# A change to a kernel

A Trainium2 kernel in raw Bass. Each change is traced through the code before it is run; then its result is given, and at the end why.

## The inputs

From the reference program:

~~~python
kernel_name = 'mk_gnn_resnorm_d2_gnn_r8_31c97c'
~~~

The reference program's inputs, by name, type and shape:

~~~text
x: float32 [12500, 64]
src: int32 [400000]
dst: int32 [400000]
edge_attr_64: float32 [400000, 64]
L0_gnn_u: float32 [16, 64]
L0_gnn_W1: float32 [128, 64]
L0_gnn_b1: float32 [64]
L0_gnn_g1: float32 [64]
L0_gnn_be1: float32 [64]
L0_gnn_W2: float32 [128, 64]
L0_gnn_b2: float32 [64]
L0_gnn_g2: float32 [64]
L0_gnn_be2: float32 [64]
L1_gnn_W: float32 [64, 64]
L1_gnn_b: float32 [64]
L1_gnn_eps: float32 []
~~~

## The kernel

This version passes the check below. Parts that the changes do not touch are left out, as marked.

~~~python
import concourse.bass as bass
from concourse import mybir
from contextlib import ExitStack
class Chain:
    def __init__(self, engine, sem, base=0):
        self.engine, self.sem, self.base, self.n = engine, sem, base, 0
    def link(self, instruction):
        self.n += 1
        instruction.then_inc(self.sem, 1)
        self.engine.wait_ge(self.sem, self.base + self.n)
def reuse(engine, sem, n):
    if not (isinstance(n, int) and n == 0):
        engine.wait_ge(sem, n)
def at(k, each, offset):
    return k * each + offset
def wait_at(engine, sem, k, each, offset):
    if not isinstance(k, int) or k * each + offset > 0:
        engine.wait_ge(sem, k * each + offset)
# ... lines 19 to 25 left out
def gnn_kernel(nc, x, src, dst, edge, W1, b1, g1, be1, W2, b2, g2, be2, W3, b3, eps1, out):
    fp32 = mybir.dt.float32
    int32 = mybir.dt.int32
# ... lines 29 to 32 left out
    ds = bass.ds
    P = 128
    NODES, D = x.shape
    EDGES = edge.shape[0]
    EPS = 1e-5
    TG = 5
    EG = TG * P
    S = 5
    G = EDGES // EG
    SB = G // S
    WIN = 48
    NW = -(-NODES // WIN)
    HC = TG * D
    NP = 125
    NT = NODES // NP
# ... lines 48 to 52 left out
    TABLE_POOL = 3 * NODES // 4
    BODY = 4 * S
    BODIES = G // BODY
    PAIRS = G // 2
    assert EDGES == G * EG and G == SB * S and SB <= P and NODES == NP * NT and NT == PIECES * PT
    edge_v = edge.rearrange("(g p j) c -> g p j c", p=P, j=TG)
    src_v = src.rearrange("(sb n) -> sb n", sb=SB)
    dst_v = dst.rearrange("(sb n) -> sb n", sb=SB)
# ... lines 61 to 63 left out
    h_dram = nc.dram_tensor("h_scratch", (G, D, EG), fp32, kind="Internal").ap()
    x1_dram = nc.dram_tensor("x1_scratch", (NODES, D), fp32, kind="Internal").ap()
    counts_dram = nc.dram_tensor("counts_scratch", (NODES,), fp32, kind="Internal").ap()
    shares_dram = nc.dram_tensor("shares_scratch", (NODES,), fp32, kind="Internal").ap()
    x1_v = x1_dram.rearrange("(p t) c -> p (t c)", p=NP)
    def col(v):
        return v.rearrange("(a b) -> a b", b=1)
    ctx = ExitStack()
    with ctx:
        def sb(where, name, shape, dt=fp32):
            return where.enter_context(nc.sbuf_tensor(name, shape, dt))
        in_use = []
        def sem(name):
            in_use.append(nc.alloc_semaphore(name))
            return in_use[-1]
# ... lines 79 to 84 left out
        steps = ctx.enter_context(nc.semaphore("steps"))
        def carry_wait(engine):
            engine.sem_inc(steps, 1)
        gathered_x = [ctx.enter_context(nc.semaphore(f"gathered_x{s}")) for s in range(2 * S)]
        gathered_x1 = [ctx.enter_context(nc.semaphore(f"gathered_x1{s}")) for s in range(2 * S)]
        gathered_general = ctx.enter_context(nc.semaphore("gathered_general"))
        table = sb(ctx, "table", [P, NODES + WIN])
        x_nodes = sb(ctx, "x_nodes", [NP, NT * D])
        src_idx = sb(ctx, "src_idx", [P, (SB + 1) * S * TG], int32)
        rel5 = sb(ctx, "rel5", [P, G, TG])
        base_all = sb(ctx, "base_all", [P, G])
        base_row = sb(ctx, "base_row", [1, SB, 8], int32)
        idx_ring = sb(ctx, "idx_ring", [P, S, TG], int32)
        ident = sb(ctx, "ident", [P, P])
        halves = sb(ctx, "halves", [P, P])
        window = sb(ctx, "window", [P, WIN])
        flag = sb(ctx, "flag", [1, 1], int32)
        W1_sb = sb(ctx, "W1_sb", [2 * D, D])
        W2_sb = sb(ctx, "W2_sb", [2 * D, D])
        W3T = sb(ctx, "W3T", [2 * D, D])
        b1c = sb(ctx, "b1c", [P, 1])
        g1c = sb(ctx, "g1c", [P, 1])
        be1c = sb(ctx, "be1c", [P, 1])
        b2c = sb(ctx, "b2c", [D, 1])
        g2c = sb(ctx, "g2c", [D, 1])
        be2c = sb(ctx, "be2c", [D, 1])
        b3row = sb(ctx, "b3row", [NP, D])
        eps1c = sb(ctx, "eps1c", [P, 1])
        eps_c = sb(ctx, "eps_c", [P, 1])
        scale_col = sb(ctx, "scale_col", [P, 1])
        shift_col = sb(ctx, "shift_col", [P, 1])
        scale2 = sb(ctx, "scale2", [D, 1])
        shift2 = sb(ctx, "shift2", [D, 1])
        epsP = sb(ctx, "epsP", [P, 1])
        PS = ctx.enter_context(nc.psum_tensor("PS", [P, 8, 512], fp32))
# ... lines 120 to 123 left out
        table_bytes = table[0:D, 0:NODES].bitcast(mybir.dt.uint8)
        x3 = x_nodes[:, :].rearrange("p (t c) -> p t c", c=D)
        table_t = table[:, 0:NODES].rearrange("f (p t) -> f t p", t=NT)
        idx_flat = idx_ring[:, :, :].rearrange("p s j -> p (s j)")
        EVERY = S
        PERIODS = BODY // EVERY
# ... lines 130 to 141 stand in the diff
            _, columns = nc.values_load_multi_w_load_instructions(
                copied_at[row:row + 1, ds(at(k, 1, 0), 1), step * STEP:(step + 1) * STEP].rearrange("o a n -> o (a n)"),
                [kind], min_val=TABLE_AT, max_val=TABLE_AT + WORD * (NODES - 1),
                skip_runtime_bounds_check_because="src holds numbers of nodes")
            for n, column in enumerate(columns):
                last = copy(to[:, T % 2, step * STEP + n:step * STEP + n + 1].bitcast(mybir.dt.uint8),
# ... lines 148 to 153 stand in the diff
            return nc.vector.tensor_copy(to, of)
        def outside(dve, chain, cur, rel, base, parts):
            one = cur[:, 1, :]
            chain.link(nc.vector.tensor_scalar(cur[:, 0, :], rel, 0.0, None, ALU.is_lt))
            chain.link(nc.vector.tensor_scalar(one, rel, float(WIN - 1), None, ALU.is_gt))
# ... lines 159 to 163 left out
        pair_regs = [[nc.vector.alloc_register(f"window_reg_{two}_{s}") for s in range(S)] for two in range(2)]
        def pair_windows(dve, two):
            return [dve.snap(reg, min_val=0, max_val=NODES - 1) for reg in pair_regs[two]]
        def load_pair_windows(dve, i, two):
            dve.load(pair_regs[two], base_row[0:1, ds(i, 1), 0:S].rearrange("o a q -> o (a q)"))
            return pair_windows(dve, two)
        def all_bodies(engine, body):
            body(0, BODY)
            with engine.Fori(1, BODIES) as k:
                body(k, BODY)
            body(BODIES, G - BODIES * BODY)
        def load_windows(dve, i):
            dve.load(window_regs, base_row[0:1, ds(i, 1), 0:S].rearrange("o a q -> o (a q)"))
        def windows_of_turn(dve):
            return [dve.snap(reg, min_val=0, max_val=NODES - 1) for reg in window_regs]
        def index_tiles(rows):
            return rows[:, :].bitcast(fp32).rearrange("sb (q p j) -> sb q j p", q=S, j=TG)
        def turn_indices(pe, n, q, tiles, put):
            for j in range(TG):
                to = banks(2 * (n % 2), 2, P, TG * P)[:, j * P:j * P + SB]
                last = nc.tensor.transpose(to, tiles[:, q, j, :], ident[0:SB, 0:SB])
            last.then_inc(put, 1)
        def take_indices(n, q, to):
            put = banks(2 * (n % 2), 2, P, TG * P).rearrange("p (j c) -> p j c", j=TG)
            return nc.vector.tensor_copy(to.rearrange("p (sb q j) -> p q j sb", q=S, j=TG)[:, q, :, :],
                                         put[:, :, 0:SB])
        s_x = sem("s_x")
        s_w = sem("s_w")
        s_dst = sem("s_dst")
        s_first = sem("s_first")
        WEIGHTS = 15
# ... lines 195 to 203 stand in the diff
            with ExitStack() as prep:
                src_rows = sb(prep, "src_rows", [SB, S * EG], int32)
                iota_i = sb(prep, "iota_i", [P, WIN], int32)
                s_src = sem("s_src")
                s_zero = sem("s_zero")
# ... lines 209 to 213 left out
                pieces_taken = sem("pieces_taken")
                with nc.Block() as block:
                    @block.sync
                    def _(sp):
                        sp.dma_start(src_rows[:, :], src_v).then_inc(s_src, 16)
# ... lines 219 to 225 stand in the diff
                        for to, of in ((W3_sb[:, 0, :], W3), (W3_sb[:, 1, :], W3), (W1_sb[:, :], W1),
                                       (b1c[0:D, :], col(b1)), (b1c[D:P, :], col(b1)),
                                       (g1c[0:D, :], col(g1)), (g1c[D:P, :], col(g1)),
                                       (be1c[0:D, :], col(be1)), (be1c[D:P, :], col(be1)),
                                       (W2_sb[:, :], W2), (b2c[:, :], col(b2)), (g2c[:, :], col(g2)),
                                       (be2c[:, :], col(be2)), (b3row[:, :], b3.partition_broadcast(NP)),
                                       (eps_c[:, :], eps1.partition_broadcast(P))):
                            act.dma_start(to, of).then_inc(s_w, 16)
                    @block.gpsimd
                    def _(pool):
                        nc.gpsimd.memset(ident[:, :], 0.0).then_inc(s_zero, 1)
                        pool.wait_ge(s_zero, 1)
                        nc.gpsimd.affine_select(out=ident[:, :], in_=ident[:, :], compare_op=ALU.not_equal,
# ... lines 239 to 243 left out
                        nc.gpsimd.memset(src_idx[:, G * TG:], 0)
# ... lines 245 to 250 left out
                    def _(pe):
                        pe.wait_ge(s_ident, 1)
                        for q in range(S):
# ... lines 254 to 256 left out
                            turn_indices(pe, q, q, index_tiles(src_rows), pieces_put)
                    @block.vector
                    def _(dve):
                        nc.vector.memset(table[:, TABLE_POOL:], 0.0)
                        dve.wait_ge(s_src, 16)
                        for q in range(S):
                            part = src_rows[:, q * EG:(q + 1) * EG]
                            nc.vector.tensor_copy(part.bitcast(fp32), part).then_inc(src_float, 1)
                        dve.wait_ge(src_float, S)
# ... lines 266 to 271 stand in the diff
                            take_indices(q, q, src_idx[:, 0:G * TG]).then_inc(pieces_taken, 1)
                        dve.wait_ge(pieces_taken, S)
                        nc.vector.tensor_copy(idx_flat, src_idx[:, 0:S * TG])
            most = sb(here, "most", [P, 1])
            least = sb(here, "least", [P, 1])
            bad = sb(here, "bad", [P, 1])
            flag_f = sb(here, "flag_f", [1, 1])
            RING = 2 * S
            Z = sb(here, "Z", [P, RING, TG, 2 * D])
            ZT = sb(here, "ZT", [P, 2, EG])
            h_ring = sb(here, "h_ring", [P, 5, EG])
            stats = sb(here, "stats", [P, G * 6])
# ... lines 284 to 287 left out
            ones_bf = sb(here, "ones_bf", [P, D], bf16)
            hot = sb(here, "hot_a", [P, 5, 2, TG, WIN], bf16)
            rows_dve = sb(here, "a_rows_by_dve", [D, 2, P])
            rows_act = sb(here, "a_rows_by_act", [D, 2, P])
            hot_out = sb(here, "hot_outside", [P, TG, WIN], bf16)
# ... lines 293 to 298 stand in the diff
            x_ready = sem("a_x_ready")
            sums_zeroed = sem("sums_zeroed")
            counts_done = sem("counts_done")
            ga_hot_ready = sem("ga_hot_ready")
            ga_summed = sem("ga_summed")
# ... lines 304 to 306 left out
            def by_engine(k, s):
                return s % EVERY == COPIED_SLOT % EVERY and not (isinstance(k, int) and k * BODY + s < A_COPIED_SLOT)
            def copied_count(k, s):
                return at(k, PERIODS, (s - COPIED_SLOT % EVERY) // EVERY - (PERIODS - 1))
            def chunks_of(k, s):
                if not (isinstance(k, int) and k == 0):
# ... lines 313 to 320 left out
            def copies_in_turn(k, s):
                return EVERY * (PERIODS - 1) <= s if isinstance(k, int) and k == 0 else k is not BODIES
# ... lines 323 to 334 left out
            e_loaded = [sem(f"e_loaded{r}") for r in range(RING)]
            gathered = gathered_x
# ... lines 337 to 349 left out
            with nc.Block() as block:
                @block.sync
                def _(sp):
                    def body(k, slots):
                        for s in range(slots):
                            if isinstance(k, int) and k == 0 and s == RING:
                                sp.wait_ge(copied_at_stored, 16)
                                for row in range(2):
# ... lines 358 to 365 stand in the diff
                    sp.wait_ge(sums_zeroed, 1)
                @block.gpsimd
                def _(pool):
                    for g in range(G):
                        r = g % RING
                        if g >= RING:
                            pool.wait_ge(rows_done, g + 1 - RING)
# ... lines 373 to 378 stand in the diff
                                out=Z[:, r, j, 0:D], out_offset=None, in_=x,
                                in_offset=bass.IndirectOffsetOnAxis(ap=src_idx[:, n:n + 1], axis=0)
                            ).then_inc(gathered[r], 16)
                    pool.wait_ge(counts_out, 16)
                    nc.gpsimd.memset(table[D:P, :], 0.0).then_inc(sums_zeroed, 1)
                @block.tensor
                def _(pe):
                    pe.wait_ge(dst_float, 1)
                    for q in range(S):
                        if q >= 2:
                            pe.wait_ge(dst_taken, q - 1)
                        turn_indices(pe, q, q, index_tiles(dst_rows), dst_put)
                    pe.wait_ge(first_float, 1)
                    for c in range(0, G, 512):
                        n = min(512, G - c)
                        last = nc.tensor.matmul(PS[:, 4 + c // 512, 0:n], ones_row[:, :],
                                                base_f[0:1, c:c + n], start=True, stop=True)
                    last.then_inc(base_put, 1)
                    pe.wait_ge(s_w, 16 * WEIGHTS)
                    nc.tensor.transpose(PS[:, 6, 0:D], W3_sb[:, :, :].rearrange("o a i -> o (a i)"),
                                        ident[0:D, 0:D]).then_inc(w3_put, 1)
# ... lines 400 to 403 left out
                    def turn_rows(k, s):
                        r = s % RING
                        wait_at(pe, zt_taken, k, BODY, s - 1)
                        pe.wait_ge(e_loaded[r], at(k, 32, 16 * (s // RING) + 16))
                        put = banks(2 * (s % 2), 2, P, EG)
                        for c in chunks_of(k, s - 2):
                            pe.wait_ge(x_ready, 2 * (c + 1))
                        own = (BY_DVE, BY_ACT) if by_engine(k, s) else ()
                        for j, copied, rows in ((BY_DVE, dve_copied, rows_dve), (BY_ACT, act_copied, rows_act)):
                            if j in own:
                                pe.wait_ge(copied, copied_count(k, s))
                                nc.tensor.matmul(put[D:P, j * P:(j + 1) * P], Z[:, r, j, D:2 * D], ident[:, :],
# ... lines 416 to 427 stand in the diff
                            g = k * BODY + s
                            return sum(48 if c >= A_COPIED_SLOT else 16 * TG for c in range(g % RING, g + 1, RING))
                        return at(k, 2 * 48, 48 * (s // RING + 1) + 2 * (16 * TG - 48))
                    def turn_x(k, s):
                        if chunks_of(k, s):
                            pe.wait_ge(s_x, 16)
                            pe.wait_ge(zt_taken, s + 1)
                        for c in chunks_of(k, s):
                            for u in range(2):
                                last = nc.tensor.transpose(PS[:, x_bank(c), u * NP:(u + 1) * NP],
                                                           x_nodes[:, (4 * c + 2 * u) * D:(4 * c + 2 * u + 2) * D],
                                                           ident[0:NP, 0:NP])
                            last.then_inc(x_put, 1)
                    def dense(k, s, alone):
                        q, ab = s // 2, s % 2
                        bank = 4 + 2 * (q % 2)
                        pe.wait_ge(zt_taken, at(k, BODY, s + 1))
# ... lines 445 to 452 left out
                        pe.wait_ge(hot_ready, at(k, BODY, s + 1))
# ... lines 454 to 465 left out
                    pe.wait_ge(count_added, G)
                    pe.wait_ge(h_ready, PAIRS + 1)
                    with pe.If(pe.value_load(flag[0:1, 0:1], min_val=0, max_val=1) > 0):
                        pe.sem_inc(ga_summed, 1)
                        with pe.Fori(0, G) as g:
# ... lines 471 to 486 left out
                def _(act):
                    def store(k, q):
                        act.wait_ge(h_ready, at(k, 10, q + 1))
                        act.dma_start(h_dram[ds(at(k, BODY, 2 * q), 2)].rearrange("g f c -> (g f) c"),
                                      h_ring[:, q % 5, :]).then_inc(h_stored[q % 5], 16)
                    def body(k, slots):
                        for s in range(slots):
                            act.wait_ge(rows_done, at(k, BODY, s + 1))
                            wait_at(act, dense_done, k, BODY, s - 1)
                            act.activation(ZT[:, s % 2, :], banks(2 * (s % 2), 2, P, EG), ACT.Copy).then_inc(zt_taken, 1)
                            if s % 2 == 1 and not (isinstance(k, int) and k == 0 and s == 1):
# ... lines 498 to 502 left out
                            if slots == BODY and s % EVERY < P // STEP and copies_in_turn(k, s):
                                if isinstance(k, int) and s == EVERY * (PERIODS - 1):
                                    act.wait_ge(x_ready, 2 * CHUNKS)
                                    act.wait_ge(copied_at_loaded, 32)
                                copy_rows(act, mybir.EngineType.Activation, 1, k, s // EVERY, s % EVERY, by_act, rows_act,
                                          act_copied)
                    all_bodies(act, body)
                    store(BODIES, 1)
                    act.wait_ge(h_ready, PAIRS + 1)
                    act.dma_start(h_dram[G - 1], h_ring[0:D, 2, :]).then_inc(h_stored[2], 16)
# ... lines 513 to 517 left out
                def _(dve):
# ... lines 519 to 523 left out
                    nc.vector.tensor_copy(base_row[:, :, 0:S], base_in[:, :].rearrange("o (sb q) -> o sb q", q=S))
                    nc.vector.tensor_copy(base_f[:, :], base_in[:, :]).then_inc(first_float, 1)
# ... lines 526 to 530 left out
                    chain.link(nc.vector.tensor_copy(base_all[:, :], banks(4, 2, P, G)))
                    chain.link(nc.vector.tensor_tensor(
                        rel5[:, :, :], rel5[:, :, :],
                        base_all[:, :].unsqueeze(2).to_broadcast([P, G, TG]), ALU.subtract))
# ... lines 535 to 540 left out
                    for c in (0, D):
                        last = nc.vector.tensor_tensor(halves[:, c:c + D], ident[:, 0:D], ident[:, D:P], ALU.add)
# ... lines 543 to 550 left out
                    def one_hot(k, s):
                        wait_at(dve, dense_done, k, BODY, s + 1 - 10)
                        nc.vector.tensor_tensor(
                            hot[:, s // 2 % 5, s % 2, :, :], window[:, :].unsqueeze(1).to_broadcast([P, TG, WIN]),
# ... lines 555 to 560 left out
                    def copy_steps(k, q):
                        steps = P // STEP * PERIODS
                        for n in range(q * steps * 2 // BODY, (q + 1) * steps * 2 // BODY):
                            T, step = n // (P // STEP), n % (P // STEP)
# ... lines 565 to 571 left out
                    def pair(k, q, firsts):
                        bank = 4 + 2 * (q % 2)
                        dve.wait_ge(dense_done, at(k, BODY, 2 * q + 2))
# ... lines 575 to 583 left out
                    def body(k, slots):
# ... lines 585 to 594 left out
                        if slots < BODY:
                            q = slots // 2
                            bank = 4 + 2 * (q % 2)
                            dve.wait_ge(dense_done, G)
                            nc.vector.bn_stats(stats[:, 6 * (G - 1):6 * G], PS[:, bank, 0:HC]).then_inc(stats_done, 1)
# ... lines 600 to 607 left out
                    dve.wait_ge(count_added, G)
                    with dve.If(dve.value_load(flag[0:1, 0:1], min_val=0, max_val=1) > 0):
# ... lines 610 to 631 left out
                        dve.wait_ge(ga_added, G * NW + 1)
                    dve.sem_inc(counts_done, 1)
                    chain = Chain(dve, a_chain)
                    dve.wait_ge(stats_done, G)
# ... lines 636 to 650 left out
        def pass_b(here):
# ... lines 652 to 672 left out
            with nc.Block() as block:
                @block.gpsimd
                def _(pool):
# ... lines 676 to 680 left out
                def _(sp):
# ... lines 682 to 688 left out
                    sp.dma_start(hT[0:D, 2, :], h_dram[G - 1]).then_inc(h_loaded[2], 16)
                @block.scalar
                def _(act):
                    def silu(k, q, parts):
                        act.wait_ge(h_loaded[q % 5], at(k, 32, 16 * (q // 5) + 16))
# ... lines 694 to 696 left out
                    def take(k, q, slots):
                        act.wait_ge(turned, at(k, 10, q + 1))
# ... lines 699 to 710 left out
                def _(pe):
                    def turn_rows(k, q, parts):
                        pe.wait_ge(silu_done, at(k, 10, q + 1))
# ... lines 714 to 728 left out
                    def body(k, slots):
                        for q in range(slots // 2):
                            turn_rows(k, q + 1, D if slots < BODY and q + 1 == slots // 2 else P)
                            pe.wait_ge(rows_dve, at(k, 10, q + 1))
                            pe.wait_ge(rows_act, at(k, 10, q + 1))
                            pe.wait_ge(hot_ready, at(k, 10, q + 1))
# ... lines 735 to 745 left out
                def _(dve):
# ... lines 747 to 753 left out
                    def take(k, q, slots):
                        dve.wait_ge(turned, at(k, 10, q + 1))
# ... lines 756 to 758 left out
                    def add(k, s, firsts):
                        dve.wait_ge(summed, at(k, 10, s // 2 + 1))
                        wait_at(dve, added, k, BODY, s)
                        first = firsts[s // S][s % S]
                        own = PS[s % 2 * D:(s % 2 + 1) * D, 4 + s % 4 // 2 * 2, s % 2 * WIN:(s % 2 + 1) * WIN]
# ... lines 764 to 798 left out
        with ExitStack() as here:
# ... lines 800 to 813 left out
            with nc.Block() as block:
                @block.sync
                def _(sp):
# ... lines 817 to 821 left out
                def _(act):
# ... lines 823 to 830 left out
                def _(pe):
# ... lines 832 to 852 left out
                def _(dve):
# ... lines 854 to 907 left out
        with ExitStack() as here:
# ... lines 909 to 941 left out
            with nc.Block() as block:
                @block.sync
                def _(sp):
# ... lines 945 to 953 left out
                def _(pool):
# ... lines 955 to 958 left out
                    sums = table[D:P, 3 * QUARTER:NODES]
# ... lines 960 to 971 left out
                def _(pe):
                    pe.wait_ge(means_done, 3)
                    pe.wait_ge(last_mean_done, 1)
                    def turn(i):
                        for s in range(S):
                            if not isinstance(i, int):
                                pe.wait_ge(h2_ready, (i - 1) * S + s + 1)
                            nc.tensor.matmul(PS[0:D, s, 0:CN].rearrange("f (t p) -> f t p", t=CT),
                                             W2_sb[:, :], table_t[:, ds((i * S + s) * CT, CT), :],
# ... lines 981 to 985 left out
                    for i in range(PIECES):
                        if i >= 2:
                            pe.wait_ge(n_z_ready, i - 1)
                        for s in range(S):
                            pe.wait_ge(act_ready[s], i + 1)
                            for t in range(CT):
                                last = nc.tensor.transpose(halves_of(PS, i)[:, s * CT + t, :],
                                                           act_ring[:, s, t * NP:(t + 1) * NP], ident[0:D, 0:D])
                            last.then_inc(act_turned[s], 1)
                @block.scalar
                def _(act):
                    def turn(i):
                        for s in range(S):
                            act.wait_ge(h2_put, i * S + s + 1)
                            carry_wait(act)
                            act.activation(table_t[0:D, ds((i * S + s) * CT, CT), :],
# ... lines 1002 to 1009 left out
                    def silu(i):
                        for s in range(S):
                            reuse(act, act_turned[s], i)
                            carry_wait(act)
                            act.activation(act_ring[:, s, :].rearrange("f (t p) -> f t p", t=CT),
                                           table_t[0:D, ds((i * S + s) * CT, CT), :], ACT.Silu,
# ... lines 1016 to 1029 left out
                def _(dve):
# ... lines 1031 to 1035 left out
                    def turn(i):
                        for s in range(S):
                            k = i * S + s
                            dve.wait_ge(h2_ready, k + 1)
                            nc.vector.bn_stats(stats[:, ds(k * 6, 6)], table_t[0:D, ds(k * CT, CT), :]
# ... lines 1041 to 1073 left out
        with ExitStack() as here:
            RING = 2 * S
            E = sb(here, "E", [P, RING, TG, D])
            X = sb(here, "X", [P, RING, TG, D])
            AHEAD = 3
            SUMS = 4
            msg = sb(here, "msg_c", [P, RING, TG, D])
# ... lines 1081 to 1086 stand in the diff
            gathered = gathered_x1
            sum_put = sem("sum_put")
            hot_ready = sem("c_hot_ready")
            msg_ready = sem("c_msg_ready")
            summed = sem("c_summed")
# ... lines 1092 to 1095 left out
            def by_engine(k, s):
                return s % EVERY == COPIED_SLOT % EVERY and not (isinstance(k, int) and k * BODY + s < COPIED_SLOT)
            def copied_count(k, s):
                return at(k, PERIODS, (s - COPIED_SLOT % EVERY) // EVERY)
# ... lines 1100 to 1103 left out
            with nc.Block() as block:
                @block.sync
                def _(sp):
                    def load(k, s):
                        wait_at(sp, sum_put, k, BODY, s + 1 - RING)
                        sp.dma_start(E[:, s % RING, :, :], edge_v[at(k, BODY, s)]).then_inc(e_loaded[s % RING], 16)
# ... lines 1110 to 1115 stand in the diff
                    for g in range(G):
                        r = g % RING
                        if g >= RING:
                            pool.wait_ge(sum_put, g + 1 - RING)
# ... lines 1120 to 1125 stand in the diff
                                out=X[:, r, j, :], out_offset=None, in_=x1_dram,
                                in_offset=bass.IndirectOffsetOnAxis(ap=src_idx[:, n:n + 1], axis=0)
                            ).then_inc(gathered[r], 16)
                @block.tensor
                def _(pe):
                    def edge_sum(k, s):
                        r = s % RING
                        wait_at(pe, msg_ready, k, BODY, s + 1 - SUMS)
                        pe.wait_ge(e_loaded[r], at(k, 32, 16 * (s // RING) + 16))
# ... lines 1135 to 1142 stand in the diff
                        T = copied_count(k, s)
                        pe.wait_ge(dve_copied, T)
                        nc.tensor.matmul(PS[:, s % SUMS, BY_DVE * D:(BY_DVE + 1) * D], rows_dve[:, s // EVERY % 2 ^ 1, :],
                                         ident[0:D, 0:D], start=False, stop=False)
                        pe.wait_ge(act_copied, T)
                        nc.tensor.matmul(PS[:, s % SUMS, BY_ACT * D:(BY_ACT + 1) * D], rows_act[:, s // EVERY % 2 ^ 1, :],
                                         ident[0:D, 0:D], start=False, stop=False)
                        pe.wait_ge(gathered[r], at(k, 2 * 48, 48 * (s // RING) + (48 if r == COPIED_SLOT else 16 * TG)))
                        nc.tensor.matmul(PS[:, s % SUMS, 0:BY_ACT * D], ident[:, :], X_r[:, 0:BY_ACT * D],
                                         start=False, stop=True).then_inc(sum_put, 1)
                    def segment_sum(k, s):
                        pe.wait_ge(hot_ready, at(k, BODY, s + 1))
                        pe.wait_ge(msg_ready, at(k, BODY, s + 1))
                        wait_at(pe, added, k, BODY, s + 1 - SUMS)
                        for j in range(TG):
                            last = nc.tensor.matmul(PS[D:P, SUMS + s % SUMS, 0:WIN], msg[:, s % RING, j, :], hot[:, s % RING, j, :],
# ... lines 1159 to 1165 left out
                    for c in range(CHUNKS):
# ... lines 1167 to 1169 left out
                        for u in range(2):
                            last = nc.tensor.transpose(PS[:, c % S, u * NP:(u + 1) * NP],
                                                       x_nodes[:, (4 * c + 2 * u) * D:(4 * c + 2 * u + 2) * D],
                                                       ident[0:NP, 0:NP])
# ... lines 1174 to 1180 left out
                def _(act):
                    def body(k, slots):
                        for s in range(slots):
                            act.wait_ge(sum_put, at(k, BODY, s + 1))
                            wait_at(act, summed, k, BODY, s + 1 - RING)
                            act.activation(msg[:, s % RING, :, :].rearrange("p t c -> p (t c)"), PS[:, s % SUMS, 0:HC],
                                           ACT.Relu).then_inc(msg_ready, 1)
                            if slots == BODY and s % EVERY < P // STEP:
                                copy_rows(act, mybir.EngineType.Activation, 1, k, s // EVERY, s % EVERY, by_act, rows_act,
# ... lines 1190 to 1198 left out
                def _(dve):
                    def one_hot(k, s):
                        wait_at(dve, summed, k, BODY, s + 1 - RING)
                        nc.vector.tensor_tensor(
                            hot[:, s % RING, :, :], window[:, :].unsqueeze(1).to_broadcast([P, TG, WIN]),
                            rel5[:, ds(at(k, BODY, s), 1), :].rearrange("p a t -> p (a t)").unsqueeze(2)
                            .to_broadcast([P, TG, WIN]), ALU.is_equal).then_inc(hot_ready, 1)
                    def add(k, s, first):
                        dve.wait_ge(summed, at(k, BODY, s + 1))
                        wait_at(dve, added, k, BODY, s)
                        nc.vector.tensor_tensor(table[D:P, ds(first, WIN)], table[D:P, ds(first, WIN)],
                                                PS[D:P, SUMS + s % SUMS, 0:WIN], ALU.add).then_inc(added, 1)
                    def body(k, slots):
                        for s in range(slots):
                            if s % S == 0:
                                load_windows(dve, at(k, 4, s // S))
# ... lines 1215 to 1218 left out
                            if slots == BODY and s % EVERY < P // STEP:
                                copy_rows(dve, mybir.EngineType.DVE, 0, k, s // EVERY, s % EVERY, by_dve, rows_dve, dve_copied)
# ... lines 1221 to 1230 left out
        with ExitStack() as here:
# ... lines 1232 to 1246 left out
            with nc.Block() as block:
                @block.sync
                def _(sp):
                    with sp.If(sp.value_load(flag[0:1, 0:1], min_val=0, max_val=1) > 0):
                        with sp.Fori(0, G) as g:
# ... lines 1252 to 1254 left out
                def _(pool):
                    with pool.If(pool.value_load(flag[0:1, 0:1], min_val=0, max_val=1) > 0):
                        with pool.Fori(0, G) as g:
                            pool.wait_ge(idx_in, g + 1)
                            carry_wait(pool)
                            for j in range(TG):
                                nc.gpsimd.indirect_dma_start(
                                    out=X[:, j, :], out_offset=None, in_=x1_dram,
# ... lines 1263 to 1265 left out
                def _(act):
                    with act.If(act.value_load(flag[0:1, 0:1], min_val=0, max_val=1) > 0):
# ... lines 1268 to 1273 left out
                def _(pe):
# ... lines 1275 to 1287 left out
                def _(dve):
                    with dve.If(dve.value_load(flag[0:1, 0:1], min_val=0, max_val=1) > 0):
                        dve.sem_inc(added, 1)
                        dve.sem_inc(moved_on, 1)
                        with dve.Fori(0, G) as g:
                            nc.vector.tensor_copy(idx_ring[:, 0, :], src_idx[:, ds(g * TG, TG)]).then_inc(idx_in, 1)
# ... lines 1294 to 1316 left out
        with ExitStack() as here:
# ... lines 1318 to 1332 left out
            with nc.Block() as block:
                @block.sync
                def _(sp):
# ... lines 1336 to 1341 left out
                def _(pe):
# ... lines 1343 to 1350 left out
                def _(act):
# ... lines 1352 to 1367 left out
                def _(dve):
                    chain = Chain(dve, o_chain)
                    def bias(i):
                        dve.wait_ge(lin_put, i + 1)
                        nc.vector.tensor_tensor(lin[:, i % 2, :, :], halves_of(PS, i),
                                                b3row[:, :].unsqueeze(1).to_broadcast(wide_z), ALU.add).then_inc(biased, 1)
# ... lines 1374 to 1409 left out
~~~

## The check

Each version is built for the chip and then run in the instruction-level simulator with its race detector on. The run must end, and the outputs must be finite and agree with the reference within bounds. A version can fail by a data race, a semaphore race, a deadlock, NaN or inf, wrong values, a read of memory that it has not written, or a refusal by the build. The simulator fills memory that was never written with NaN and refuses most reads of bytes that still belong to an earlier tile. The race detector takes semaphore waits and drains, with what follows from them, as order. Queue order serves between TensorE's matmuls and transposes, except in the row-tile case below; on another engine it does not order a compute instruction's write after an earlier compute instruction's read, whatever the distance. It also counts as data races, when nothing orders them, two engines on one PSUM bank and 32-partition quadrant, reads included; two matmuls from different row tiles of one tiling mode into one bank and quadrant; and two Pool instructions in which different Q7 cores both read or both write the same 16 partitions, the cores being counted from each operand's start partition. A wait on an engine's compute instruction covers its earlier compute instructions. Most reads of SBUF or PSUM bytes last written under another tensor's name are refused, padding included.

## Change 1, to the kernel above

~~~diff
--- before.py
+++ after.py
@@ -130,12 +130,15 @@
         COPIED_SLOT = EVERY + 4
         BY_DVE, BY_ACT = 4, 3
         STEP = 32
-        copied_at = sb(ctx, "copied_at", [2 * PERIODS, BODIES, P], int32)
+        SENT_SLOT, BY_SP, SENT_STEP, SENT_FROM = 11, 4, 8, 2
+        copied_at = sb(ctx, "copied_at", [2 * PERIODS + 1, BODIES, P], int32)
+        rows_sent = sb(ctx, "rows_sent", [P, D])
         copied_at_stored = ctx.enter_context(nc.semaphore("copied_at_stored"))
+        sent_at_loaded = ctx.enter_context(nc.semaphore("sent_at_loaded"))
         copied_at_loaded = ctx.enter_context(nc.semaphore("copied_at_loaded"))
         counts_out = ctx.enter_context(nc.semaphore("counts_out"))
         shares_out = ctx.enter_context(nc.semaphore("shares_out"))
-        copied_at_dram = nc.dram_tensor("copied_at_scratch", (SB, 2, P), int32, kind="Internal").ap()
+        copied_at_dram = nc.dram_tensor("copied_at_scratch", (SB, 3, P), int32, kind="Internal").ap()
         COPIED = [g for g in range(COPIED_SLOT, G, EVERY)]
         def copy_rows(engine, kind, row, k, T, step, copy, to, copied):
             row = PERIODS * row + T
@@ -148,6 +151,24 @@
                             table_bytes[:, ds(column - TABLE_AT, WORD)])
             if step == P // STEP - 1:
                 last.then_inc(copied, 1)
+        def sent_slot(k, s):
+            return s == SENT_SLOT and not (isinstance(k, int) and k in (0, BODIES))
+        def send_rows(sp, k, step, rows, sent):
+            _, nodes = nc.values_load_multi_w_load_instructions(
+                copied_at[2 * PERIODS:2 * PERIODS + 1, ds(at(k, 1, 0), 1), step * SENT_STEP:(step + 1) * SENT_STEP]
+                .rearrange("o a n -> o (a n)"), [mybir.EngineType.SP], min_val=0, max_val=NODES - 1,
+                skip_runtime_bounds_check_because="src holds numbers of nodes")
+            for n, node in enumerate(nodes):
+                p = step * SENT_STEP + n
+                sp.dma_start(rows_sent[p:p + 1, :], rows[ds(node, 1), :]).then_inc(sent, 16)
+        def send_steps(sp, k, s, rows, sent):
+            if not isinstance(k, int) and SENT_FROM <= s < SENT_FROM + P // SENT_STEP:
+                send_rows(sp, k, s - SENT_FROM, rows, sent)
+        def gathered_with_sent(k, s):
+            if isinstance(k, int) and k == 0:
+                return 16 * TG * (s // 10 + 1)
+            each = 16 * (2 * TG - 1)
+            return at(k, each, 16 * TG + 16 + each * (s // BODY) + (16 * (TG - 1) if s % BODY == SENT_SLOT else 0))
         def by_act(to, of):
             return nc.scalar.activation(to, of, ACT.Copy)
         def by_dve(to, of):
@@ -195,9 +216,9 @@
         with ExitStack() as here:
             dst_rows = sb(here, "dst_rows", [SB, S * EG], int32)
             base_in = sb(here, "base_in", [1, G], int32)
-            base_f = sb(here, "base_f", [1, G])
+            base_f = base_in[:, :].bitcast(fp32)
             ones_row = sb(here, "ones_row", [1, P])
-            at_rows = sb(here, "at_rows", [SB, 2, P], int32)
+            at_rows = sb(here, "at_rows", [SB, 3, P], int32)
             at_made = sem("at_made")
             ones_col = sb(here, "ones_col", [P, 1])
             W3_sb = sb(here, "W3_sb", [D, 2, D])
@@ -219,7 +240,7 @@
                         sp.dma_start(dst_rows[:, :], dst_v).then_inc(s_dst, 16)
                         sp.dma_start(base_in[:, :], first_v, allow_slow_non_contiguous=True).then_inc(s_first, 16)
                         sp.dma_start(x_nodes[:, :], x_v.rearrange("p t c -> p (t c)")).then_inc(s_x, 16)
-                        sp.wait_ge(at_made, 2)
+                        sp.wait_ge(at_made, 3)
                         sp.dma_start(copied_at_dram, at_rows[:, :, :]).then_inc(copied_at_stored, 16)
                     @block.scalar
                     def _(act):
@@ -266,6 +287,8 @@
                         for row, j in enumerate((BY_DVE, BY_ACT)):
                             nc.vector.tensor_scalar(at_rows[:, row, :], index_tiles(src_rows)[:, COPIED_SLOT % S, j, :],
                                                     float(WORD), float(TABLE_AT), ALU.mult, ALU.add).then_inc(at_made, 1)
+                        nc.vector.tensor_copy(at_rows[:, 2, :], index_tiles(src_rows)[:, SENT_SLOT % S, BY_SP, :]
+                                              ).then_inc(at_made, 1)
                         dve.wait_ge(s_const, 1)
                         for q in range(S):
                             dve.wait_ge(pieces_put, q + 1)
@@ -293,6 +316,7 @@
             cur_out = sb(here, "cur_outside", [P, 2, TG])
             A_COPIED_SLOT = BODY + 4
             TURN_FROM = 2
+            sent = sem("a_rows_sent")
             dve_copied = sem("a_dve_copied")
             act_copied = sem("a_act_copied")
             x_put = sem("a_x_put")
@@ -358,8 +382,14 @@
                                     sp.dma_start(copied_at[row * PERIODS:(row + 1) * PERIODS, :, :],
                                                  copied_at_dram[1:, row, :].rearrange("(k t) p -> t k p", t=PERIODS)
                                                  ).then_inc(copied_at_loaded, 16)
+                                sp.dma_start(copied_at[2 * PERIODS:2 * PERIODS + 1, :, :],
+                                             copied_at_dram[SENT_SLOT // S::PERIODS, 2, :].unsqueeze(0)
+                                             ).then_inc(sent_at_loaded, 16)
                             wait_at(sp, rows_done, k, BODY, s + 1 - RING)
                             sp.dma_start(Z[:, s % RING, :, D:2 * D], edge_v[at(k, BODY, s)]).then_inc(e_loaded[s % RING], 16)
+                            if isinstance(k, int) and k == 0 and s == BODY - 1:
+                                sp.wait_ge(sent_at_loaded, 16)
+                            send_steps(sp, k, s, x, sent)
                     all_bodies(sp, body)
                     sp.wait_ge(counts_done, 1)
                     sp.dma_start(counts_dram.rearrange("(o n) -> o n", o=1), table[D:D + 1, 0:NODES]).then_inc(counts_out, 16)
@@ -373,6 +403,8 @@
                             carry_wait(pool)
                         for j in range(TG):
                             if g >= A_COPIED_SLOT and g in COPIED and j in (BY_DVE, BY_ACT):
+                                continue
+                            if sent_slot(g // BODY, g % BODY) and j == BY_SP:
                                 continue
                             n = g * TG + j
                             nc.gpsimd.indirect_dma_start(
@@ -416,12 +448,21 @@
                                                  start=True, stop=True)
                                 nc.tensor.matmul(put[0:D, j * P:(j + 1) * P], ident[0:D, 0:D],
                                                  rows[:, s // EVERY % 2 ^ 1, :], start=True, stop=True)
+                        if sent_slot(k, s):
+                            own = (BY_SP,)
+                            pe.wait_ge(sent, at(k, 16 * P, 0))
+                            nc.tensor.matmul(put[D:P, BY_SP * P:(BY_SP + 1) * P], Z[:, r, BY_SP, D:2 * D], ident[:, :],
+                                             start=True, stop=True)
+                            nc.tensor.matmul(put[0:D, BY_SP * P:(BY_SP + 1) * P], rows_sent[:, :], ident[:, :],
+                                             start=True, stop=True)
                         pe.wait_ge(gathered[r], gathered_by(k, s))
                         for j in range(TG):
                             if j not in own:
                                 last = nc.tensor.transpose(put[:, j * P:(j + 1) * P], Z[:, r, j, :], ident[:, :])
                         last.then_inc(rows_done, 1)
                     def gathered_by(k, s):
+                        if s % RING == SENT_SLOT % RING:
+                            return gathered_with_sent(k, s)
                         if s % EVERY != COPIED_SLOT % EVERY:
                             return at(k, 32 * TG, 16 * TG * (s // RING) + 16 * TG)
                         if isinstance(k, int):
@@ -1081,6 +1122,7 @@
             hot = sb(here, "hot_c", [P, RING, TG, WIN])
             rows_dve = sb(here, "rows_by_dve", [D, 2, P])
             rows_act = sb(here, "rows_by_act", [D, 2, P])
+            sent = sem("rows_sent_by_sp")
             dve_copied = sem("dve_copied")
             act_copied = sem("act_copied")
             e_loaded = [sem(f"c_e_loaded{r}") for r in range(RING)]
@@ -1110,6 +1152,7 @@
                     def body(k, slots):
                         for s in range(slots):
                             load(k, s)
+                            send_steps(sp, k, s, x1_dram, sent)
                     all_bodies(sp, body)
                 @block.gpsimd
                 def _(pool):
@@ -1120,6 +1163,8 @@
                             carry_wait(pool)
                         for j in range(TG):
                             if g in COPIED and j in (BY_DVE, BY_ACT):
+                                continue
+                            if sent_slot(g // BODY, g % BODY) and j == BY_SP:
                                 continue
                             n = g * TG + j
                             nc.gpsimd.indirect_dma_start(
@@ -1135,8 +1180,17 @@
                         nc.tensor.matmul(PS[:, s % SUMS, 0:HC], ident[:, :], E[:, r, :, :].rearrange("p t c -> p (t c)"),
                                          start=True, stop=False)
                         X_r = X[:, r, :, :].rearrange("p t c -> p (t c)")
+                        if sent_slot(k, s):
+                            pe.wait_ge(sent, at(k, 16 * P, 0))
+                            nc.tensor.matmul(PS[:, s % SUMS, BY_SP * D:(BY_SP + 1) * D], ident[:, :], rows_sent[:, :],
+                                             start=False, stop=False)
+                            pe.wait_ge(gathered[r], gathered_with_sent(k, s))
+                            nc.tensor.matmul(PS[:, s % SUMS, 0:BY_SP * D], ident[:, :], X_r[:, 0:BY_SP * D],
+                                             start=False, stop=True).then_inc(sum_put, 1)
+                            return
                         if not by_engine(k, s):
-                            pe.wait_ge(gathered[r], at(k, 32 * TG, 16 * TG * (s // RING) + 16 * TG))
+                            pe.wait_ge(gathered[r], gathered_with_sent(k, s) if s % RING == SENT_SLOT % RING else
+                                       at(k, 32 * TG, 16 * TG * (s // RING) + 16 * TG))
                             nc.tensor.matmul(PS[:, s % SUMS, 0:HC], ident[:, :], X_r, start=False,
                                              stop=True).then_inc(sum_put, 1)
                             return
~~~

### Trace

1. Hunks in order.
- Constants: `SENT_SLOT, BY_SP, SENT_STEP, SENT_FROM = 11, 4, 8, 2`. `copied_at` grows to 9 partitions. New are `rows_sent` [P, D], semaphore `sent_at_loaded`, and a third row in `copied_at_dram`.
- Helpers: `sent_slot`, `send_rows`, `send_steps`, `gathered_with_sent`.
- Preparation: `base_f` becomes `base_in[:, :].bitcast(fp32)`, and `at_rows` gets 3 rows.
- SP waits `at_made` for 3, and DVE adds a third copy that increments `at_made`.
- Pass A: semaphore `sent`. SP loads row 8 of `copied_at` and sends rows. Pool skips j = 4 in sent slots. PE reads `rows_sent` and uses a new `gathered` count.
- Pass C: the same pieces with `x1_dram`, its own `sent`, and the edge-sum matmuls in PS bank `s % SUMS`.

2. Shapes of the row indices. `h_dram[G - 1]` after `store(BODIES, 1)`, together with `copied_at_dram[1:, ...]` split as (k t) with t=4, gives SB = 4*BODIES + 1. The slice `copied_at_dram[SENT_SLOT // S::PERIODS, 2, :]` starts at 2 with step 4, so its indices are 2, 6, ..., 4*BODIES-2: exactly BODIES rows. After `unsqueeze(0)` it is [1, BODIES, P], matching `copied_at[8:9, :, :]`. Entry k is sb = 4k+2, and q = 11 % 5 = 1 gives g = 5(4k+2)+1 = 20k+11. That is slot 11 of body k. The shapes and the mapping hold.

3. Are the indices plain node numbers? `index_tiles(src_rows)[:, 1, 4, :]` is read after `dve.wait_ge(src_float, S)`, as fp32 values under `bitcast(fp32)`, and is copied to int32. No offset is applied, and `min_val=0, max_val=NODES - 1` fits. DVE increments `at_made` twice in the loop and once more, which makes 3. SP waits 3 before storing, so all rows of `at_rows` are written before the DMA.

4. Is `copied_at` row 8 loaded before SP reads it? The load is issued at k=0, s=10 after `sp.wait_ge(copied_at_stored, 16)`. At s=19 comes `sp.wait_ge(sent_at_loaded, 16)`. The first `send_rows` is in body 1, s=2, so the wait precedes it. The single DMA on this semaphore leaves only one way to reach 16.

5. Send counts in pass A. Steps run for s = 2..17, 16 steps of 8 rows: 128 DMAs, 2048 increments per body. PE waits `at(k, 16 * P, 0)` = 2048k. For k=1 that is 2048 (all of body 1), and for k=BODIES-1 it is the total. Could the wait starve? SP at s=17 waits `rows_done` >= 20k+8, reached after slot 7, before PE needs slot 11. No cycle there.

6. Is `rows_sent` overwritten early? Body k+1, s=2 waits `rows_done` >= 20(k+1)+3-10 = 20k+13. Slot 11 of body k brings the count to 20k+12, through an increment on a transpose issued after the matmul that reads `rows_sent`. The Trainium skill's TensorE page says matmuls complete in program order, so that wait covers the read. It also stops body k+1 increments from filling the 2048k wait. In pass C, `sum_put` gives the same numbers: 20k+13 against 20k+12. For the last s, 17, it needs 20k+8. Closed.

7. Gather counts for r = 1. Body 0 gives 80 at s=1 and 160 at s=11. For k=1, s=1 the formula gives 144+96 = 240, and Pool has 160+80. For k=1, s=11 it gives 144+96+64 = 304, against 240+64. For k=2, s=1: 288+96 = 384 against 304+80. For the tail body, k=BODIES, s=1: 144*BODIES+96, against 160+144(BODIES-1)+80, equal. If rows are turned ahead with k=0, s=21, the result is 240, also right. Pool's skip uses `sent_slot(g // BODY, g % BODY)`, false for 0 and BODIES, matching PE's test with a register k.

8. PE operands. `put[0:D, 512:640]` gets `rows_sent[:, :]` [128, 64] as stationary and `ident` as moving, output [64, 128], the transpose wanted. `put[D:P, 512:640]` gets the edge half of Z. Both lie in one bank, use all 128 rows and are not accumulated, so clearing of bits does no harm. In pass C, ident times `rows_sent` adds into columns 256:320, and `X_r[:, 0:256]` adds the other four j. Both follow the `start=True` matmul over 320 columns. Values come out right.

9. Now `base_f`. It used to be its own tensor and now shares every byte with `base_in`. The users on DVE are two adjacent printed lines:
`nc.vector.tensor_copy(base_row[:, :, 0:S], base_in[:, :].rearrange(...))`
`nc.vector.tensor_copy(base_f[:, :], base_in[:, :]).then_inc(first_float, 1)`
The first reads the G integers of `base_in`. The second also reads them and writes their fp32 form over the same bytes. Is the conversion inside one instruction a hazard? Both views have 4-byte elements at identical addresses, the same form as the conversion of `part` in preparation, so each element is replaced after being read.

10. Is the second copy's write ordered after the first copy's read? The first line has no `then_inc`, and no `wait_ge` or drain stands between the lines. A wait before the pair cannot cover the first copy, and `first_float` is raised only by the second. The remaining candidate is DVE queue order. The check states that, outside TensorE, queue order does not order a write after an earlier read at any distance. The Trainium skill's VectorE page calls the DRAIN after each op a start-to-start gap and not a visibility fence, so it supplies no explicit drain here either. Before the change the pair had only a shared input and separate outputs, so nothing conflicted. Afterwards it is a write after read on `base_in` with no order, on every schedule.

11. PE's reads of `base_f` wait for `first_float`, which covers the write, so that side is fine. Space: the per-partition growth is 256 bytes for `rows_sent` and 512 for `at_rows`, less 4G for `base_f`. The total cannot be formed from printed lines. `copied_at` grows only in partitions. Register use by eight SP loads per step is not decided by printed lines.

12. Weighing: the new sending path closes in counts, reuse and addressing. The aliasing of `base_f` onto `base_in` leaves two consecutive DVE copies conflicting without a semaphore. This is certain and comes early in pass A, before any row is sent. The values might still be correct in the simulator, but the detector should report this pair first. The forecast is a data race.

Verdict before the run: it fails with a data race (chance of passing: 7 in 100).

### Result

The version passed the check. It also gave the right result on a Trainium2 chip.

## Why change 1 passed

A near version failed with a data race:

~~~text
RaceCondition: Single-core race (core 0)
READ(X) without proper synchronization with prior op WRITE(X) that updates gathered_x11 to 320, but this READ only waited on gathered_x11 >= 304. The prior op is SDMA packets on SWDGE queue 0 (qPoolDynamic) engines 0,1,2,3,4,5,6,7,8,9,10,11,12,13,14,15 (#3049 on engine 0).
Prior Instruction I-22272 :  PL DMACopy out=[dt.float32@X_set+320:[[3200, 128], [1, 64]]] in=[dt.float32@x1_scratch_set:[[64, 12500], [1, 64]], dt.int32@src_idx_set+205:[[3150, 128], [1, 1]], R[Pool_last_index_22270]] queue=qPoolDynamic mode=Copy oob_is_err=True cce_op=AluOpType.bypass single_packet=False ant_dge_precooked=False  update:S[gathered_x11]+=16
[cut]
~~~

From that version to this one:

~~~diff
--- before.py
+++ after.py
@@ -168,5 +168,6 @@
             if isinstance(k, int) and k == 0:
                 return 16 * TG * (s // 10 + 1)
-            return at(k, 16 * (2 * TG - 1), 16 * TG + 16 + (16 * (TG - 1) if s == SENT_SLOT else 0))
+            each = 16 * (2 * TG - 1)
+            return at(k, each, 16 * TG + 16 + each * (s // BODY) + (16 * (TG - 1) if s % BODY == SENT_SLOT else 0))
         def by_act(to, of):
             return nc.scalar.activation(to, of, ACT.Copy)
~~~

The riskiest new number is the `gathered` wait for ring slot 1 once the tensor engine looks ahead across a body boundary. `g // BODY` and `g % BODY` on Pool put tile g = 41 in body 2, slot 1, but the look-ahead reaches it as k = 1, s = 21.

Pool's total is 160 after body 0 and 144 more per full body, so 304 after body 1. The five gathers of tile 41 bring it to 384. The new formula gives 144 + 96 + 144 * (21 // 20) = 384.

The near version lacked `each * (s // BODY)` and gave 144 + 96 = 240 there, less than the 304 already awaited for tile 31 (k = 1, s = 11). The message matches: `src_idx_set+205` is g = 41, j = 0, `X_set+320` is slot 1, and that gather raises `gathered_x11` from 304 to 320 while the read had waited only for 304. The look-ahead call itself is not printed; s = 21 is inferred from these numbers.

The deciding rule, from the code and the message, is that the wait must equal the tile's own full count. The tail agrees: with 31 bodies, 144 * 31 + 96 = 4560 = 160 + 144 * 30 + 80.

`rows_sent` is safe because its next write waits for 20k+13, past slot 11's 20k+12.

The trace in hindsight. The forecast drawn from step 10 went wrong. It took the two copies of `base_in` and `base_f[:, :]` and declared a race "on every schedule" from the check's sentence on queue order; the detector reported nothing. Nothing printed says why this pair is accepted, and a pass by the detector does not explain it. The VectorE page gives no clean cover either: it says a next op that is not held starts before the pipe is empty. Likely the in-order datapath keeps the later write behind the earlier read of the same element, and the chip result was right, but no run isolates the pair. Certainty was not justified.

Step 7 tried look-ahead only with `k=0, s=21`, where the integer branch answers. With a register k, the term `each * (s // BODY)` is what matters, and the step never evaluated it at s = 21. Its printed presence, with `s % BODY == SENT_SLOT`, showed that s can exceed 19. The other counts in steps 2 to 8 stand.

To carry over. When a change makes a semaphore's increments per body uneven, evaluate the wait for a slot reached by look-ahead, with s past the body length and k a register, against the producer's running total, and not only for slots inside the body.
